# A change to a kernel

A Trainium2 kernel in raw Bass. Each change is traced through the code before it is run; then its result is given, and at the end why.

## The inputs

From the reference program:

~~~python
kernel_name = 'mk_vit_tower_d1_tok_img768_r4_859951'
~~~

The reference program's inputs, by name, type and shape:

~~~text
x: float32 [16, 3, 112, 112]
L0_tok_conv_w: float32 [192, 3, 16, 16]
L0_tok_conv_b: float32 [192]
L0_tok_pos_table: float32 [1024, 192]
L0_attn_W_Q: float32 [12, 192, 64]
L0_attn_b_Q: float32 [12, 64]
L0_attn_W_K: float32 [12, 192, 64]
L0_attn_b_K: float32 [12, 64]
L0_attn_W_V: float32 [12, 192, 64]
L0_attn_b_V: float32 [12, 64]
L0_attn_W_O: float32 [12, 64, 192]
L0_attn_b_O: float32 [192]
L0_ffn_gate_w: float32 [8, 192]
L0_ffn_w13: float32 [8, 1024, 192]
L0_ffn_w2: float32 [8, 192, 512]
L0_ffn_norm_w: float32 [8, 192]
~~~

## The kernel

This version passes the check below. Parts that the changes do not touch are left out, as marked.

~~~python
from contextlib import ExitStack
import numpy as np
import concourse.bass as bass
from concourse import mybir
IMAGES, CHANNELS, SIDE, PATCH = 16, 3, 112, 16
PER_SIDE = SIDE // PATCH
TOK = PER_SIDE * PER_SIDE
D = 192
DA, DR = 128, 64
HEADS, DH = 12, 64
QKV = HEADS * DH
HP = HEADS // 2
EXPERTS, TOPK, HID = 8, 2, 512
N = IMAGES * TOK
CAP = -(-5 * TOPK * N // (4 * EXPERTS))
GRID = 32
PT = 2 * TOK
PAIRS = IMAGES // 2
PH = 4
SLOT = 64
EVEN = TOK + 1
KC = CHANNELS * PATCH * PATCH // 128
STRIDE = 256
EROWS = (CAP + 1) // 2
EC = 2 * EROWS
JT = HID // 128
XW = D + 4
LAID = 112
ONCHIP = ((EXPERTS - 2, 0), (EXPERTS - 2, 1), (EXPERTS - 1, 0), (EXPERTS - 1, 1))
PARTS = 2
QUARTERS = 4
FAR = float(1 << 20)
LN_EPS, RMS_EPS = 1e-5, 1e-6
RMS_GAIN, RMS_BIAS = 1.0 + RMS_EPS / 4, LN_EPS * RMS_EPS / 4
IGNORE = -100000.0
def vit_block(nc, patches, conv_w, w_qkv, w_o, w13, w2, by_column, by_row, before, masking, blank, zeros, numbers, out):
    f32, f32r, bf16, u32 = mybir.dt.float32, mybir.dt.float32r, mybir.dt.bfloat16, mybir.dt.uint32
    ALU, ACT, AX = mybir.AluOpType, mybir.ActivationFunctionType, mybir.AxisListType
    slots = nc.dram_tensor("slots", [EXPERTS * STRIDE, XW], f32, kind="Internal").ap()
    parts = nc.dram_tensor("parts", [TOPK * N + EXPERTS * STRIDE, D], f32, kind="Internal").ap()
    with ExitStack() as ctx:
        def sb(name, shape, dt=f32):
            return ctx.enter_context(nc.sbuf_tensor(name, shape, dt))
        def sem(name):
            return ctx.enter_context(nc.semaphore(name))
        convw = sb("convw", [128, KC, D])
        raw = sb("raw", [128, 3 * 2 * QKV])
        wqkv = sb("wqkv", [128, 3, 2, 2, QKV], f32r)
        wo = sb("wo", [128, HP, D])
        columns = sb("columns", [128, 128 + 3 * HP + 2 * EXPERTS])
        ident = columns[:, 0:128]
        bq, bk, bv = (columns[:, 128 + w * HP:128 + (w + 1) * HP] for w in range(3))
        gatew = columns[0:D // 2, 128 + 3 * HP:128 + 3 * HP + 2 * EXPERTS].rearrange("q (c e) -> q c e", c=2)
        rowwise = sb("rowwise", [PT, 3 * D + TOPK * EXPERTS + 2 * TOPK * PAIRS])
        posb, convb, bo = (rowwise[:, w * D:(w + 1) * D] for w in range(3))
        eno = rowwise[:, 3 * D:3 * D + TOPK * EXPERTS].rearrange("q (k e) -> q k e", k=TOPK)
        tno = rowwise[:, 3 * D + TOPK * EXPERTS:].rearrange("q (p k c) -> q p k c", k=TOPK, c=2)
        earlier = sb("earlier", [PT, PT], bf16)
        ones = sb("ones", [PT, PT], bf16)
        masks = sb("masks", [128, 128 + 3 * PT], bf16)
        identb, causal = masks[:, 0:128], masks[:, 128:128 + 3 * PT]
        mhalf = sb("mhalf", [PT, 2])
        mean = sb("mean", [D // 2, D // 2])
        gatec = sb("gatec", [D // 2, 2, EXPERTS])
# ... lines 65 to 68 left out
        yA = sb("yA", [128, 2, PH, 128], f32r)
        yR = sb("yR", [128, PH, 128], f32r)
        qT = sb("qT", [128, HP, PH, 2, SLOT])
        kT = sb("kT", [128, HP, PH, 2, TOK])
        v = sb("v", [128, PH, QKV])
        stats = sb("stats", [PT, 2, 6])
        mv = sb("mv", [PT, 2, 2])
        ve = sb("ve", [PT, 2])
        rstd = sb("rstd", [PT, 2])
        sm = sb("sm", [128, 2, HEADS, TOK])
        prob = sb("prob", [128, 2, HEADS, SLOT])
        smax = sb("smax", [128, HEADS])
        ssum = sb("ssum", [128, 2, HEADS])
        srec = sb("srec", [128, 2, HEADS])
        probT = sb("probT", [128, HP, 2, TOK])
        zs = sb("zs", [128, 2, HP, PT])
        bvx = sb("bvx", [128, HP, PT])
        h2 = sb("h2", [PT, PH, D])
        h2T = sb("h2T", [D // 2, 2, PT])
        stats2 = sb("stats2", [PT, 2, 6])
        mv2 = sb("mv2", [PT, 2, 2])
        ve2 = sb("ve2", [PT, 2, 2])
        scale2 = sb("scale2", [PT, PH, 2])
        shift2 = sb("shift2", [PT, PH, 2])
        bscale = sb("bscale", [PT, PH, 2])
        row = sb("row", [PT, 2, TOPK, XW])
        top = sb("top", [PT, 2, 8])
        topi = sb("topi", [PT, 2, 8], u32)
        oneh = sb("oneh", [PT, 2, TOPK, EXPERTS])
        both = sb("both", [PT, 2, EXPERTS], bf16)
        seen = sb("seen", [PT, EXPERTS], bf16)
        gap = sb("gap", [PT, 2])
        ratio = sb("ratio", [PT, 2])
        picked = sb("picked", [PT, TOPK, EXPERTS])
        place = sb("place", [PT, TOPK])
        far = sb("far", [PT, TOPK])
        first = sb("first", [PT, 2, TOPK])
        slotf = sb("slotf", [PT, TOPK])
        slot = sb("slot", [PT, PH, TOPK], u32)
        wsum = sb("wsum", [PT, 1])
        share = sb("share", [PT, 2, TOPK])
        csum = sb("csum", [PT, 1])
        base = sb("base", [PT, PAIRS, D])
        W13 = 2 * HID
        RAW = 2 * W13 + 2
        raw13 = [raw[:, j * RAW:(j + 1) * RAW] for j in range(2)]
        wsp = wqkv[:].rearrange("q w s c n -> q (w s c n)")[:, 0:8 * W13].rearrange("q (j s c n) -> q j s c n", j=2, s=2, c=2)
        cwe = sb("cwe", [EROWS, EXPERTS, 2])
        toke = sb("toke", [EROWS, EXPERTS, 2], u32)
        zeA = sb("zeA", [128, 2, 2, EC], f32r)
        zeR = sb("zeR", [128, 2, EC], f32r)
        tokens_row = sb("tokens_row", [EROWS, N])
        member = sb("member", [EROWS, len(ONCHIP), N], f32r)
        yo = sb("yo", [EROWS, len(ONCHIP), 2, D], f32r)
        xflat = xp[:].rearrange("p a c t -> p (a c t)")
        w2s = xflat[:, 0:2 * JT * D].rearrange("p (j t d) -> p j t d", j=2, t=JT)
        xe = xflat[:, 2 * JT * D:2 * JT * D + 4 * XW].rearrange("p (j r d) -> p j r d", j=2, r=2)
        vflat = v[:].rearrange("p a n -> p (a n)")
        hT = vflat[:, 0:2 * JT * EC].rearrange("p (j t n) -> p j t n", j=2, t=JT)
        sg = vflat[:, 2 * JT * EC:2 * JT * EC + 4 * EC].rearrange("p (k n) -> p k n", k=4)
        qflat = qT[:].rearrange("p a b c d -> p (a b c d)")
        ye = qflat[:, 0:4 * D].rearrange("p (j r d) -> p j r d", j=2, r=2)
        part = sb("part", [PT, TOPK, PAIRS, D])
        ps = ctx.enter_context(nc.psum_tensor("ps", [128, 8, 512], f32))
        ld_columns, ld_rowwise, ld_before, ld_masks, ld_wo, zeroed = (sem(x) for x in ("ld_columns", "ld_rowwise", "ld_before", "ld_masks", "ld_wo", "zeroed"))
        ld_conv = [sem(f"ld_conv{j}") for j in range(2)]
        ld_x = [sem(f"ld_x{p}") for p in range(PH)]
        ld_qkv = [sem(f"ld_qkv{w}") for w in range(3)]
        ld_w = [sem(f"ld_w{j}") for j in range(2)]
        ld_d = [sem(f"ld_d{j}") for j in range(2)]
        ld_e = [sem(f"ld_e{j}") for j in range(2)]
        y_zeroed, all_zeroed, filler_ready = (sem(x) for x in ("y_zeroed", "all_zeroed", "filler_ready"))
        conv_done, yt_done, v_done, qk_done = (sem(x) for x in ("conv_done", "yt_done", "v_done", "qk_done"))
        s_done, pt_done, z_done, wo_done = (sem(x) for x in ("s_done", "pt_done", "z_done", "wo_done"))
        h2t_done, lg_done, before_done = (sem(x) for x in ("h2t_done", "lg_done", "before_done"))
        h_ready, mv_ready, rstd_ready, y_ready, hb_ready = (sem(x) for x in ("h_ready", "mv_ready", "rstd_ready", "y_ready", "hb_ready"))
        yhi_ready, ylo_ready, v_ready, q_ready = (sem(x) for x in ("yhi_ready", "ylo_ready", "v_ready", "q_ready"))
        k_ready, whi_ready, wlo_ready = (sem(x) for x in ("k_ready", "whi_ready", "wlo_ready"))
        sm_ready, exp_ready, p_ready = (sem(x) for x in ("sm_ready", "exp_ready", "p_ready"))
        pt_ready, z_ready = (sem(x) for x in ("pt_ready", "z_ready"))
        h2_ready, mv2_ready, scale2_ready, index_ready = (sem(x) for x in ("h2_ready", "mv2_ready", "scale2_ready", "index_ready"))
        h2T_ready, row_ready, bscale_ready = (sem(x) for x in ("h2T_ready", "row_ready", "bscale_ready"))
        bvx_ready, bo_done, bo_ready = (sem(x) for x in ("bvx_ready", "bo_done", "bo_ready"))
        both_ready, gap_ready, ratio_ready = (sem(x) for x in ("both_ready", "gap_ready", "ratio_ready"))
        before_read, slot_ready, seen_ready, base_ready = (sem(x) for x in ("before_read", "slot_ready", "seen_ready", "base_ready"))
        scattered = [[sem(f"scattered{a}{k}") for k in range(TOPK)] for a in range(2)]
        dve_seq, pool_seq = sem("dve_seq"), sem("pool_seq")
        et_done, gu_done, down_done = sem("et_done"), sem("gu_done"), sem("down_done")
        zehi_ready, zelo_ready, sg_ready, hT_ready = (sem(x) for x in ("zehi_ready", "zelo_ready", "sg_ready", "hT_ready"))
        ehi_ready, elo_ready, toke_ready, ye_ready = (sem(x) for x in ("ehi_ready", "elo_ready", "toke_ready", "ye_ready"))
        sent = [[sem(f"sent{j}{r}") for r in range(2)] for j in range(2)]
        ld_numbers = sem("ld_numbers")
        ld_part = [[sem(f"ld_part{k}{b}") for b in range(PARTS)] for k in range(TOPK)]
        member_ready, yohi_ready, yolo_ready, combined = (sem(x) for x in ("member_ready", "yohi_ready", "yolo_ready", "combined"))
        out_ready, stored = sem("out_ready"), sem("stored")
        CA = KC // 2
        FIRST, LAST = range(PH), range(PH, PAIRS)
        block = ctx.enter_context(nc.Block())
        def conv_bank(p):
            return PH + p if p < PH else 6
        def yt_bank(p):
            return p if p < PH else 7 if p < PAIRS - 2 else p % 2
        STEPS = range(-2, PAIRS + 3)
        def in_pairs(p):
            return 0 <= p < PAIRS
        def embedded(s):
            return (s + PH + 2,) if -2 <= s < 2 else ()
        def quarter(t, b):
            n = PAIRS // QUARTERS
            return t[b * n * PT:(b + 1) * n * PT, :].rearrange("(p q) d -> q p d", q=PT)
        def quarter_of(t, b):
            n = PAIRS // QUARTERS
            return t[:, b * n:(b + 1) * n, :]
        def all_sent(engine):
            for j in range(2):
                for r in range(2):
                    engine.wait_ge(sent[j][r], 16 * (EXPERTS // 2 - 1))
        def load_part(engine, k, b):
            n = PAIRS // PARTS
            rows_ = parts[k * N + b * n * PT:k * N + (b + 1) * n * PT, :]
            engine.dma_start(part[:, k, b * n:(b + 1) * n, :], rows_.rearrange("(p q) d -> q p d", q=PT)).then_inc(ld_part[k][b], 16)
        @block.sync
        def _(sp):
            def load_w13(e, j):
                sp.dma_start(raw13[j], w13[e]).then_inc(ld_w[j], 16)
            def load_w2(e, j):
                sp.dma_start(w2s[:, j], w2[e]).then_inc(ld_d[j], 16)
            def load_slots(e, j):
                sp.dma_start(xe[:, j], slots[bass.ds(e * STRIDE, STRIDE), :].rearrange("(p two) d -> p two d", two=2)).then_inc(ld_e[j], 16)
            sp.dma_start(convw[:, 0:CA], conv_w[:, 0:CA]).then_inc(ld_conv[0], 16)
            sp.dma_start(xp[:, 0], patches[0]).then_inc(ld_x[0], 16)
            sp.dma_start(convw[:, CA:KC], conv_w[:, CA:KC]).then_inc(ld_conv[1], 16)
            for p in FIRST[1:]:
                sp.dma_start(xp[:, p], patches[p]).then_inc(ld_x[p], 16)
            for w in range(3):
                sp.dma_start(raw[:, w * 2 * QKV:(w + 1) * 2 * QKV], w_qkv[w]).then_inc(ld_qkv[w], 16)
            for p in FIRST:
                sp.wait_ge(conv_done, p + 1)
                sp.dma_start(xp[:, p], patches[PH + p]).then_inc(ld_x[p], 16)
            sp.dma_start(wo[:], w_o).then_inc(ld_wo, 16)
            for e in range(EXPERTS):
                sp.dma_start(slots[e * STRIDE:(e + 1) * STRIDE, :], blank[e * STRIDE:(e + 1) * STRIDE, :]).then_inc(zeroed, 16)
            sp.dma_start(parts[0:TOPK * N, :].rearrange("(q n) d -> q (n d)", q=LAID), zeros).then_inc(zeroed, 16)
            sp.wait_ge(wlo_ready, 3)
            for j in range(2):
                load_w13(j, j)
            sp.wait_ge(conv_done, PAIRS)
            for j in range(2):
                load_w2(j, j)
            sp.dma_start(tokens_row[:], numbers).then_inc(ld_numbers, 16)
            for a in range(2):
                for k in range(TOPK):
                    sp.wait_ge(scattered[a][k], 16 * PAIRS // 2)
            load_slots(0, 0)
            load_slots(1, 1)
            for e in range(EXPERTS - 2):
                j = e % 2
                sp.wait_ge(elo_ready, e + 1)
                sp.wait_ge(zelo_ready, e + 1)
                load_w13(e + 2, j)
                sp.wait_ge(et_done, e + 1)
                sp.wait_ge(toke_ready, e + 1)
                load_slots(e + 2, j)
                if e >= 1:
                    sp.wait_ge(down_done, 2 * e)
                    load_w2(e + 1, 1 - j)
            sp.wait_ge(down_done, 2 * (EXPERTS - 2))
            load_w2(EXPERTS - 1, 1)
            all_sent(sp)
            for b in range(PARTS):
                for k in range(TOPK):
                    load_part(sp, k, b)
            for b in range(QUARTERS):
                sp.wait_ge(out_ready, b + 1)
                sp.dma_start(quarter(out, b), quarter_of(base, b)).then_inc(stored, 16)
            sp.wait_ge(stored, 16 * QUARTERS)
        @block.tensor
        def _(pe):
            mm = nc.tensor.matmul
            def conv(p):
                pe.wait_ge(ld_x[p % PH], 16 * (1 + p // PH))
                if p >= PH:
                    pe.wait_ge(h_ready, p)
                if p == PAIRS - 1:
                    pe.wait_ge(h2T_ready, 1)
                for c in range(KC):
                    if p == 0 and c % CA == 0:
                        pe.wait_ge(ld_conv[c // CA], 16)
                    last = mm(ps[0:PT, conv_bank(p), 0:D], xp[:, p % PH, c, :], convw[:, c, :], start=(c == 0), stop=(c == KC - 1))
                last.then_inc(conv_done, 1)
            def transpose_y(p):
                bank = yt_bank(p)
                pe.wait_ge(y_ready, p + 1)
                if p == PH:
                    pe.wait_ge(h_ready, PH)
                    pe.wait_ge(bo_ready, 1)
                elif p == PH + 1:
                    pe.wait_ge(ylo_ready, p)
                elif p > PH:
                    pe.wait_ge(sm_ready, PH)
                nc.tensor.transpose(ps[:, bank, 0:PT], y[:, p % 2, 0:DA], ident[0:PT, 0:PT])
                nc.tensor.transpose(ps[0:DR, bank, 128:128 + PT], y[:, p % 2, DA:D], ident[0:PT, 0:PT]).then_inc(yt_done, 1)
            def values(p):
                pe.wait_ge(wlo_ready, 3)
                pe.wait_ge(ylo_ready, p + 1)
                if p >= 1:
                    pe.wait_ge(pt_ready, p)
                q = p % PH
                for j in range(2):
                    c = slice(384 * j, 384 * (j + 1))
                    o = ps[:, 2 + j, 0:384]
                    mm(o, yA[:, 0, q, :], wqkv[:, 2, 0, 0, c], start=True, stop=False)
                    mm(o, yA[:, 0, q, :], wqkv[:, 2, 1, 0, c], start=False, stop=False)
                    mm(o, yA[:, 1, q, :], wqkv[:, 2, 0, 0, c], start=False, stop=False)
                    mm(o, yR[:, q, :], wqkv[:, 2, 0, 1, c], start=False, stop=False)
                    last = mm(o, yR[:, q, :], wqkv[:, 2, 1, 1, c], start=False, stop=True)
                last.then_inc(v_done, 1)
            def queries_keys(half):
                pe.wait_ge(ylo_ready, PH * (half + 1))
                for n in range(2 * HP):
                    w, hp = n // HP, n % HP
                    if half and n == 2:
                        pe.wait_ge(z_ready, PH - 1)
                    if not half and hp == 0:
                        pe.wait_ge(wlo_ready, w + 1)
                    if n >= 4:
                        if n - 4 < HP:
# ... lines 296 to 300 left out
                    def tokens(t):
                        return t.rearrange("p a (i s) -> p (a i) s", i=2)[:, :, 0:EVEN]
                    mm(o, wqkv[:, w, 0, 0, c], tokens(yA[:, 0]), start=True, stop=False)
                    mm(o, wqkv[:, w, 0, 0, c], tokens(yA[:, 1]), start=False, stop=False)
                    mm(o, wqkv[:, w, 1, 0, c], tokens(yA[:, 0]), start=False, stop=False)
                    mm(o, wqkv[:, w, 0, 1, c], tokens(yR[:]), start=False, stop=False)
                    mm(o, wqkv[:, w, 1, 1, c], tokens(yR[:]), start=False, stop=True).then_inc(qk_done, 1)
            def scores(p):
                if p >= 1:
                    pe.wait_ge(sm_ready, p)
                for hp in range(HP):
# ... lines 312 to 315 left out
                    if hp % 3 == 0:
                        mm(ps[:, hp // 3, 0:3 * PT], identb, causal, start=True, stop=False)
                    for i in range(2):
                        c = (hp % 3) * PT + i * TOK
                        for a in range(2):
                            r = slice(DH * a, DH * (a + 1))
                            last = mm(ps[r, hp // 3, c:c + TOK], qT[r, hp, p % PH, i, :], kT[r, hp, p % PH, i, :], start=False, stop=(hp % 3 == 2 and i == 1))
                last.then_inc(s_done, 1)
            def transpose_p(p):
                pe.wait_ge(p_ready, p + 1)
                pe.wait_ge(v_ready, p + 1)
                for hp in range(HP):
                    last = nc.tensor.transpose(ps[:, 2 + hp // 3, (hp % 3) * 128:(hp % 3 + 1) * 128],
                                               prob[:, p % 2, 2 * hp:2 * hp + 2].rearrange("p a t -> p (a t)"), ident[:])
                last.then_inc(pt_done, 1)
            def outputs(p):
                pe.wait_ge(pt_ready, p + 1)
                if p >= 1:
                    pe.wait_ge(z_ready, p)
                for hp in range(HP):
                    for i in range(2):
                        r = slice(SLOT * i, SLOT * (i + 1))
                        for a in range(2):
                            hd = 2 * hp + a
                            last = mm(ps[DH * a:DH * (a + 1), 4 + i, hp * TOK:(hp + 1) * TOK], v[r, p % PH, DH * hd:DH * (hd + 1)], probT[r, hp, a, :],
                                      start=True, stop=True)
                last.then_inc(z_done, 1)
            def project(p):
                pe.wait_ge(z_ready, p + 1)
                if p >= 1:
                    pe.wait_ge(h2T_ready, p)
                pe.wait_ge(h_ready, PAIRS - 1 if p == 0 else PAIRS)
                for c in range(HP):
                    last = mm(ps[0:PT, 6, 0:D], zs[:, p % 2, c, :], wo[:, c, :], start=(c == 0), stop=(c == HP - 1))
                last.then_inc(wo_done, 1)
            def transpose_h2(p):
                pe.wait_ge(h2_ready, p + 1)
                for c in range(2):
                    last = nc.tensor.transpose(ps[0:D // 2, 6, 256 + c * PT:256 + (c + 1) * PT], h2[:, p % PH, c * D // 2:(c + 1) * D // 2], ident[0:PT, 0:PT])
                last.then_inc(h2t_done, 1)
            def logits(p):
                pe.wait_ge(h2T_ready, p + 1)
                if p >= 1:
                    pe.wait_ge(before_read, p)
                else:
                    pe.wait_ge(ylo_ready, PH + 2)
                for c in range(2):
                    last = mm(ps[0:PT, 7, 256:256 + EXPERTS], h2T[:, c, :], gatec[:, c, :], start=(c == 0), stop=(c == 1))
                last.then_inc(lg_done, 1)
            def count_before(p):
                pe.wait_ge(both_ready, p + 1)
                if p >= 1:
                    pe.wait_ge(seen_ready, p)
                mm(ps[0:PT, 7, 264:264 + EXPERTS], earlier[:], both[:, p % 2, :], start=True, stop=False)
                mm(ps[0:PT, 7, 264:264 + EXPERTS], ones[:], seen[:], start=False, stop=True).then_inc(before_done, 1)
            def bias_values():
                pe.wait_ge(ld_wo, 16)
                pe.wait_ge(bvx_ready, 1)
                pe.wait_ge(h_ready, PH)
                for c in range(HP):
                    mm(ps[0:PT, 7, 0:D], bvx[:, c, :], wo[:, c, :], start=(c == 0), stop=(c == HP - 1))
                for c in range(2):
                    last = mm(ps[0:D // 2, 7, 256:256 + EXPERTS], mean[:], gatew[:, c, :], start=(c == 0), stop=(c == 1))
                last.then_inc(bo_done, 1)
            def keep_busy(n, bank):
                for _ in range(n):
                    mm(ps[:, bank, :], filler[:, 0:128], filler[:], start=True, stop=True)
            pe.wait_ge(filler_ready, 1)
            keep_busy(8, 0)
# ... lines 385 to 430 left out
            def transpose_x(e, j):
                for r in range(2):
                    c = r * EROWS
                    nc.tensor.transpose(ps[:, j, c:c + EROWS], xe[0:EROWS, j, r, 0:DA], ident[0:EROWS, 0:EROWS])
                    last = nc.tensor.transpose(ps[0:DR, j, EC + c:EC + c + EROWS], xe[0:EROWS, j, r, DA:D], ident[0:EROWS, 0:EROWS])
                last.then_inc(et_done, 1)
            def gate_up(e):
                j = e % 2
                pe.wait_ge(zehi_ready, e + 1)
                pe.wait_ge(elo_ready, e + 1)
                for jt in range(JT):
                    if e >= 1:
                        pe.wait_ge(hT_ready, JT * (e - 1) + jt + 1)
                    for u in range(2):
# ... lines 445 to 452 left out
                        last = mm(o, wsp[:, j, 1, 1, w], zeR[:, j, :], start=False, stop=True)
                    last.then_inc(gu_done, 1)
            def down(e):
                j = e % 2
                pe.wait_ge(hT_ready, JT * (e + 1))
                pe.wait_ge(ld_d[j], 16 * (e // 2 + 1))
                for r in range(2):
# ... lines 460 to 463 left out
                    for jt in range(JT):
                        last = mm(ps[0:EROWS, 6 + r, 0:D], hT[:, j, jt, r * EROWS:(r + 1) * EROWS], w2s[:, j, jt, :],
                                  start=(jt == 0), stop=(jt == JT - 1))
                    last.then_inc(down_done, 1)
            for e in range(2):
                pe.wait_ge(ld_e[e], 16)
                transpose_x(e, e)
            keep_busy(4, 2)
            def combine(i):
                pe.wait_ge(member_ready, i + 1)
                pe.wait_ge(yolo_ready, i + 1)
                if i == 0:
                    pe.wait_ge(zelo_ready, EXPERTS)
                    pe.wait_ge(hT_ready, JT * (EXPERTS - 1) + 2)
                for p in range(PAIRS):
                    o = ps[0:PT, p // 2, (p % 2) * D:(p % 2 + 1) * D]
                    mm(o, member[:, i, p * PT:(p + 1) * PT], yo[:, i, 0, :], start=(i == 0 and p % 2 == 0), stop=False)
                    last = mm(o, member[:, i, p * PT:(p + 1) * PT], yo[:, i, 1, :], start=False, stop=(i == len(ONCHIP) - 1 and p % 2 == 1))
                    if i == len(ONCHIP) - 1 and p % 2:
                        last.then_inc(combined, 1)
            gate_up(0)
            for e in range(EXPERTS - 2):
# ... lines 486 to 498 left out
        def _(act):
            A = nc.scalar.activation
# ... lines 501 to 504 left out
            def y_hi(p):
                act.wait_ge(yt_done, p + 1)
                q, bank = p % PH, yt_bank(p)
                A(yA[:, 0, q, :].rearrange("q (i s) -> q i s", i=2)[:, :, 0:TOK], ps[:, bank, 0:PT].rearrange("q (i t) -> q i t", i=2), ACT.Copy)
                A(yR[0:DR, q, :].rearrange("q (i s) -> q i s", i=2)[:, :, 0:TOK], ps[0:DR, bank, 128:128 + PT].rearrange("q (i t) -> q i t", i=2),
                  ACT.Copy).then_inc(yhi_ready, 1)
            def queries_keys(half, some):
                for n in some:
                    w, hp = n // HP, n % HP
                    act.wait_ge(qk_done, 2 * HP * half + n + 1)
                    o = ps[:, (0, 1, 4, 5)[n % 4], 0:2 * PH * EVEN].rearrange("p (s t) -> p s t", t=EVEN)
                    if not w:
                        A(qT[:, hp].rearrange("q a i s -> q (a i) s")[:, :, 0:TOK], o[:, :, 0:TOK], ACT.Identity,
                          bias=bq[:, hp:hp + 1]).then_inc(q_ready, 1)
            def split_qkv(w):
                act.wait_ge(ld_qkv[w], 16)
                A(wqkv[:, w, 0].rearrange("q c n -> q (c n)"), raw[:, 2 * QKV * w:2 * QKV * (w + 1)], ACT.Copy).then_inc(whi_ready, 1)
            def diagonal(p):
                act.wait_ge(pt_done, p + 1)
                if p >= 1:
                    act.wait_ge(z_done, p)
                A(probT[:].rearrange("k (b h) a t -> k b (h a) t", b=2), ps[:, 2:4, 0:384].rearrange("k b (h q) -> k b h q", q=SLOT)[:, :, :, 0:TOK],
                  ACT.Copy).then_inc(pt_ready, 1)
            def weigh_second(p):
                act.wait_ge(gap_ready, p + 1)
                if p >= 2:
                    act.wait_ge(bscale_ready, p - 1)
                act.wait_ge(scale2_ready, p + 1)
                A(ratio[:, p % 2:p % 2 + 1], gap[:, p % 2:p % 2 + 1], ACT.Exp, scale=scale2[:, p % PH, 0:1]).then_inc(ratio_ready, 1)
            def exponentials(p):
                act.wait_ge(sm_ready, p + 1)
                if p >= 2:
                    act.wait_ge(pt_done, p - 1)
                A(prob[:, p % 2, :, 0:TOK], sm[:, p % 2], ACT.Exp, scale=DH ** -0.5).then_inc(exp_ready, 1)
            def values(p):
                act.wait_ge(v_done, p + 1)
                A(v[:, p % PH, :].rearrange("r (j n) -> r j n", j=2), ps[:, 2:4, 0:384], ACT.Copy).then_inc(v_ready, 1)
            def outputs(p):
                act.wait_ge(z_done, p + 1)
                if p >= 2:
                    act.wait_ge(wo_done, p - 1)
                A(zs[:, p % 2].rearrange("q h (i t) -> q i h t", i=2), ps[:, 4:6, 0:HP * TOK].rearrange("q i (h t) -> q i h t", t=TOK), ACT.Copy).then_inc(z_ready, 1)
            def rows(p):
                act.wait_ge(scale2_ready, p + 1)
                if p == 0:
                    act.wait_ge(ld_rowwise, 16)
                if p >= 2:
                    for k in range(TOPK):
                        act.wait_ge(scattered[p % 2][k], 16 * (p // 2))
                A(row[:, p % 2, :, 0:D], h2[:, p % PH, None, :].to_broadcast([PT, TOPK, D]), ACT.Identity, scale=scale2[:, p % PH, 1:2],
                  bias=shift2[:, p % PH, 1:2])
                A(row[:, p % 2, :, D + 1:D + 3], tno[:, p], ACT.Copy).then_inc(row_ready, 1)
            def transposed_h2(p):
                act.wait_ge(h2t_done, p + 1)
                if p >= 1:
                    act.wait_ge(lg_done, p)
                A(h2T[:], ps[0:D // 2, 6, 256:256 + 2 * PT].rearrange("q (c t) -> q c t", c=2), ACT.Copy).then_inc(h2T_ready, 1)
            def bases_of(p):
                act.wait_ge(bscale_ready, p + 1)
                A(base[:, p, :], h2[:, p % PH, :], ACT.Identity, scale=bscale[:, p % PH, 0:1], bias=bscale[:, p % PH, 1:2]).then_inc(base_ready, 1)
            def split_hi(e, c):
                j = e % 2
                if c == 0:
                    act.wait_ge(ld_w[j], 16 * (e // 2 + 1))
                A(wsp[:, j, 0, c, :], raw13[j][:, c * W13:(c + 1) * W13], ACT.Copy).then_inc(ehi_ready, 1)
            split_qkv(0)
            act.wait_ge(y_zeroed, 1)
# ... lines 572 to 579 left out
            queries_keys(0, range(HP))
            A(bvx[:], bv[:, :, None].to_broadcast([128, HP, PT]), ACT.Copy).then_inc(bvx_ready, 1)
            for s in STEPS:
                if in_pairs(s):
                    diagonal(s)
                if s in (0, 1, 2):
                    y_hi(PH + s)
                if in_pairs(s - 2):
                    rows(s - 2)
                if s in (PAIRS - 2, PAIRS - 1):
                    split_hi(s - PAIRS + 2, 0)
                if in_pairs(s + 2) and s != PH - 2:
                    exponentials(s + 2)
                if in_pairs(s + 1):
                    values(s + 1)
                if s == PH - 2:
                    y_hi(PAIRS - 1)
                if in_pairs(s):
                    outputs(s)
                if s == PAIRS:
                    split_hi(1, 1)
                if in_pairs(s - 1):
                    transposed_h2(s - 1)
                if in_pairs(s - 2):
                    weigh_second(s - 2)
                if in_pairs(s - 3):
                    bases_of(s - 3)
                if s == PAIRS - 2:
                    split_hi(0, 1)
                if s == PH - 2:
                    queries_keys(1, range(HP))
                    exponentials(s + 2)
            def x_hi(e):
                j = e % 2
                act.wait_ge(et_done, e + 1)
                A(zeA[:, j, 0, :], ps[:, j, 0:EC], ACT.Copy, scale=raw13[j][:, 2 * W13:2 * W13 + 1])
                A(zeR[0:DR, j, :], ps[0:DR, j, EC:2 * EC], ACT.Copy, scale=raw13[j][0:DR, 2 * W13 + 1:2 * W13 + 2]).then_inc(zehi_ready, 1)
            def silu(e, jt):
                act.wait_ge(gu_done, JT * e + jt + 1)
                if e >= 1:
                    act.wait_ge(hT_ready, JT * (e - 1) + jt + 1)
                A(sg[:, jt, :], ps[:, 2 + jt, 0:EC], ACT.Silu).then_inc(sg_ready, 1)
            def weigh(e):
                j = e % 2
                act.wait_ge(toke_ready, e + 1)
                for r in range(2):
                    act.wait_ge(down_done, 2 * e + r + 1)
                    if (e, r) in ONCHIP:
                        A(yo[:, ONCHIP.index((e, r)), 0, :], ps[0:EROWS, 6 + r, 0:D], ACT.Copy, scale=cwe[:, e, r:r + 1]).then_inc(yohi_ready, 1)
                        continue
                    if e >= 2:
                        act.wait_ge(sent[j][r], 16 * (e // 2))
                    A(ye[0:EROWS, j, r, :], ps[0:EROWS, 6 + r, 0:D], ACT.Copy, scale=cwe[:, e, r:r + 1]).then_inc(ye_ready, 1)
            for e in range(2):
                x_hi(e)
# ... lines 635 to 648 left out
        def _(pool):
            P = nc.gpsimd
# ... lines 651 to 662 left out
            def power(out_, tmp, in_, scale, eps):
                nonlocal n
                P.tensor_scalar(tmp, in_, scale, eps, ALU.mult, ALU.add).then_inc(pool_seq, 1)
                n += 1
                pool.wait_ge(pool_seq, n)
                return P.tensor_tensor(out_, tmp, mhalf[:, 0:1], ALU.pow)
            def norm(p):
                a = slice(p % 2, p % 2 + 1)
                pool.wait_ge(mv_ready, p + 1)
                power(rstd[:, a], ve[:, a], mv[:, p % 2, 1:2], 1.0, LN_EPS).then_inc(rstd_ready, 1)
            def scales2(p):
                nonlocal n
                a, q = p % 2, p % PH
                pool.wait_ge(mv2_ready, p + 1)
                P.tensor_scalar(ve2[:, a, 0:1], mv2[:, a, 1:2], 1.0, LN_EPS, ALU.mult, ALU.add).then_inc(pool_seq, 1)
                P.tensor_scalar(ve2[:, a, 1:2], mv2[:, a, 1:2], RMS_GAIN, RMS_BIAS, ALU.mult, ALU.add).then_inc(pool_seq, 1)
                P.tensor_scalar(shift2[:, q, 0:1], mv2[:, a, 0:1], -1.0, 0.0, ALU.mult, ALU.add).then_inc(pool_seq, 1)
                pool.wait_ge(pool_seq, n + 3)
                P.tensor_tensor(scale2[:, q, :], ve2[:, a, :], mhalf[:], ALU.pow).then_inc(pool_seq, 1)
                n += 4
                pool.wait_ge(pool_seq, n)
                P.tensor_tensor(shift2[:, q, 1:2], shift2[:, q, 0:1], scale2[:, q, 1:2], ALU.mult).then_inc(scale2_ready, 1)
            def biased(p):
                pool.wait_ge(y_ready, p + 1)
                pool.wait_ge(bo_ready, 1)
                P.tensor_tensor(h[:, p, :], h[:, p, :], bo[:], ALU.add).then_inc(hb_ready, 1)
            def scatter(p):
                pool.wait_ge(row_ready, p + 1)
                pool.wait_ge(slot_ready, p + 1)
                if p == 0:
                    pool.wait_ge(zeroed, 16 * (EXPERTS + 1))
                for k in range(TOPK):
                    P.indirect_dma_start(slots, bass.IndirectOffsetOnAxis(slot[:, p % PH, k:k + 1], 0), row[:, p % 2, k, :], None,
                                         bounds_check=EXPERTS * STRIDE - 1, oob_is_err=False).then_inc(scattered[p % 2][k], 16)
            for p in FIRST:
                norm(p)
# ... lines 699 to 719 left out
        def _(dve):
            V = nc.vector
            n = 0
            def mark(ins):
                nonlocal n
                n += 1
                ins.then_inc(dve_seq, 1)
                return n
            def then(ins):
                dve.wait_ge(dve_seq, mark(ins))
            def embed(p):
                dve.wait_ge(conv_done, p + 1)
                V.tensor_tensor(h[:, p, :], ps[0:PT, conv_bank(p), 0:D], posb[:], ALU.add).then_inc(h_ready, 1)
                dve.wait_ge(h_ready, p + 1)
                then(V.bn_stats(stats[:, p % 2, :], h[:, p, :]))
                V.bn_aggr(mv[:, p % 2, :], stats[:, p % 2, :]).then_inc(mv_ready, 1)
            def norm(p):
                dve.wait_ge(rstd_ready, p + 1)
                if p >= 2:
                    dve.wait_ge(yt_done, p - 1)
                V.tensor_scalar(y[:, p % 2, :], h[:, p, :], mv[:, p % 2, 0:1], rstd[:, p % 2:p % 2 + 1], ALU.subtract, ALU.mult).then_inc(y_ready, 1)
            def y_lo(p):
                dve.wait_ge(yhi_ready, p + 1)
                q, bank = p % PH, yt_bank(p)
                def two(t):
                    return t.rearrange("q (i s) -> q i s", i=2)
                V.tensor_tensor(two(yA[:, 1, q, :])[:, :, 0:TOK], two(ps[:, bank, 0:PT]), two(yA[:, 0, q, :].bitcast(f32))[:, :, 0:TOK], ALU.subtract)
                V.tensor_tensor(two(yR[DR:128, q, :])[:, :, 0:TOK], two(ps[0:DR, bank, 128:128 + PT]), two(yR[0:DR, q, :].bitcast(f32))[:, :, 0:TOK],
                                ALU.subtract).then_inc(ylo_ready, 1)
            def keys(half, some):
                for hp in some:
                    m = HP + hp
                    dve.wait_ge(qk_done, 2 * HP * half + m + 1)
                    o = ps[:, (0, 1, 4, 5)[m % 4], 0:2 * PH * EVEN].rearrange("q (s t) -> q s t", t=EVEN)
                    V.tensor_scalar(kT[:, hp].rearrange("q p i t -> q (p i) t"), o[:, :, 0:TOK], bk[:, hp:hp + 1], None, ALU.add).then_inc(k_ready, 1)
            def soften(p):
                a = p % 2
                masked = ps[:, 0:2, 0:3 * PT].rearrange("q b (h t) -> q b h t", t=TOK)
                largest = smax[:].rearrange("q (b h) -> q b h", b=2)
                dve.wait_ge(s_done, p + 1)
                then(V.reduce_max(largest, masked, AX.X))
                if p >= 2:
                    dve.wait_ge(exp_ready, p - 1)
                V.tensor_tensor(sm[:, a].rearrange("q (b h) t -> q b h t", b=2), masked, largest[:, :, :, None].to_broadcast([128, 2, 6, TOK]),
                                ALU.subtract).then_inc(sm_ready, 1)
            def normalise(p):
                a = p % 2
                dve.wait_ge(exp_ready, p + 1)
                then(V.reduce_sum(ssum[:, a, :], prob[:, a, :, 0:TOK], AX.X))
                then(V.reciprocal(srec[:, a, :], ssum[:, a, :]))
                V.tensor_tensor(prob[:, a, :, 0:TOK], prob[:, a, :, 0:TOK], srec[:, a, :, None].to_broadcast([128, HEADS, TOK]), ALU.mult).then_inc(p_ready, 1)
            def residual_and_choose(p, r):
                a = r % 2
                lg = ps[0:PT, 7, 256:256 + EXPERTS]
                if in_pairs(p):
                    dve.wait_ge(wo_done, p + 1)
                    dve.wait_ge(hb_ready, p + 1)
                    if p >= PH:
                        dve.wait_ge(base_ready, p - PH + 1)
                    V.tensor_tensor(h2[:, p % PH, :], ps[0:PT, 6, 0:D], h[:, p, :], ALU.add).then_inc(h2_ready, 1)
                if in_pairs(r):
                    dve.wait_ge(lg_done, r + 1)
                    largest = mark(V.max(top[:, a, :], lg))
                if in_pairs(p):
                    dve.wait_ge(h2_ready, p + 1)
                    if p >= 2:
                        dve.wait_ge(scale2_ready, p - 1)
                    moments = mark(V.bn_stats(stats2[:, p % 2, :], h2[:, p % PH, :]))
                if in_pairs(r):
                    dve.wait_ge(dve_seq, largest)
                    if r >= 2:
                        dve.wait_ge(ratio_ready, r - 1)
                    V.tensor_scalar(gap[:, a:a + 1], top[:, a, 1:2], top[:, a, 0:1], None, ALU.subtract).then_inc(gap_ready, 1)
                    V.max_index(topi[:, a, :], top[:, a, :], lg).then_inc(index_ready, 1)
                if in_pairs(p):
                    dve.wait_ge(dve_seq, moments)
                    V.bn_aggr(mv2[:, p % 2, :], stats2[:, p % 2, :]).then_inc(mv2_ready, 1)
                if in_pairs(r):
                    dve.wait_ge(index_ready, r + 1)
                    if r >= 2:
                        dve.wait_ge(seen_ready, r - 1)
                    onehot = mark(V.tensor_tensor(oneh[:, a], eno[:], topi[:, a, 0:TOPK, None].to_broadcast([PT, TOPK, EXPERTS]), ALU.is_equal))
                    V.tensor_scalar(first[:, a, :], topi[:, a, 0:TOPK], float(STRIDE), None, ALU.mult)
                    dve.wait_ge(dve_seq, onehot)
                    V.tensor_tensor(both[:, a, :], oneh[:, a, 0, :], oneh[:, a, 1, :], ALU.add).then_inc(both_ready, 1)
            def place_rows(r):
                a, q = r % 2, r % PH
                dve.wait_ge(before_done, r + 1)
                V.tensor_tensor(picked[:], oneh[:, a], ps[0:PT, 7, 264:264 + EXPERTS][:, None, :].to_broadcast([PT, TOPK, EXPERTS]), ALU.mult).then_inc(before_read, 1)
                dve.wait_ge(ratio_ready, r + 1)
                total = mark(V.tensor_scalar(wsum[:], ratio[:, a:a + 1], 1.0, None, ALU.add))
                dve.wait_ge(before_read, r + 1)
                placed = mark(V.reduce_sum(place[:], picked[:], AX.X))
                dve.wait_ge(dve_seq, total)
                halves = mark(V.reciprocal(share[:, a, 0:1], wsum[:]))
                dve.wait_ge(dve_seq, placed)
                V.tensor_scalar(far[:], place[:], float(CAP), FAR, ALU.is_ge, ALU.mult)
                slotted = mark(V.tensor_tensor(slotf[:], first[:, a, :], place[:], ALU.add))
                dve.wait_ge(dve_seq, halves)
                shared = mark(V.tensor_scalar(share[:, a, 1:2], ratio[:, a:a + 1], share[:, a, 0:1], None, ALU.mult))
                if r >= 2:
                    for k in range(TOPK):
                        dve.wait_ge(scattered[a][k], 16 * (r // 2))
                dve.wait_ge(dve_seq, slotted)
                filed = mark(V.tensor_tensor(slot[:, q, :], slotf[:], far[:], ALU.add))
                dve.wait_ge(dve_seq, shared)
                V.scalar_tensor_tensor(row[:, a, :, D], place[:], float(CAP), share[:, a, :], ALU.is_lt, ALU.mult).then_inc(slot_ready, 1)
                dve.wait_ge(dve_seq, filed)
                dve.wait_ge(slot_ready, r + 1)
                then(V.reduce_sum(csum[:], row[:, a, :, D], AX.X))
                dve.wait_ge(scale2_ready, r + 1)
                V.tensor_scalar(bscale[:, q, 0:1], csum[:], scale2[:, q, 0:1], 1.0, ALU.mult, ALU.add)
                V.scalar_tensor_tensor(bscale[:, q, 1:2], csum[:], scale2[:, q, 0:1], shift2[:, q, 0:1], ALU.mult, ALU.mult).then_inc(bscale_ready, 1)
            def split_lo(e, half):
                j = e % 2
                dve.wait_ge(ehi_ready, 2 * e + half + 1)
                last = V.tensor_tensor(wsp[:, j, 1, half, :], raw13[j][:, half * W13:(half + 1) * W13], wsp[:, j, 0, half, :].bitcast(f32), ALU.subtract)
                if half:
                    last.then_inc(elo_ready, 1)
            def split_qkv(w, c):
                dve.wait_ge(whi_ready, w + 1)
                last = V.tensor_tensor(wqkv[:, w, 1, c, :], raw[:, (2 * w + c) * QKV:(2 * w + c + 1) * QKV], wqkv[:, w, 0, c, :].bitcast(f32), ALU.subtract)
                if c:
                    last.then_inc(wlo_ready, 1)
            dve.wait_ge(ld_rowwise, 16)
            then(V.tensor_tensor(posb[:], posb[:], convb[:], ALU.add))
# ... lines 846 to 852 left out
            embed(3)
            for p in FIRST[:-1]:
                y_lo(p)
            norm(3)
            split_qkv(0, 1)
            y_lo(3)
            for w in (1, 2):
                for c in range(2):
                    split_qkv(w, c)
            dve.wait_ge(ld_columns, 16)
            dve.wait_ge(all_zeroed, 1)
            keys(0, range(HP))
            for s in STEPS:
                if s == PH - 1:
                    normalise(PH)
                if in_pairs(s - 3):
                    place_rows(s - 3)
                if in_pairs(s + 2) and s != PH - 2:
                    soften(s + 2)
                for p in embedded(s - 1):
                    norm(p)
                if s == -1:
                    dve.wait_ge(bo_done, 1)
                    V.tensor_tensor(bo[:], ps[0:PT, 7, 0:D], bo[:], ALU.add)
                    V.tensor_tensor(gatec[:], gatew, ps[0:D // 2, 7, None, 256:256 + EXPERTS].to_broadcast([D // 2, 2, EXPERTS]), ALU.subtract).then_inc(bo_ready, 1)
                if s in (0, 1, 2):
                    y_lo(PH + s)
                if s == PAIRS - 1:
                    split_lo(0, 0)
                residual_and_choose(s - 1, s - 2)
                if s == PH - 2:
                    y_lo(PAIRS - 1)
                if in_pairs(s + 2) and s != PH - 2:
                    normalise(s + 2)
                for p in embedded(s):
                    embed(p)
                if s == PAIRS - 1:
                    split_lo(0, 1)
                if s == PH - 2:
                    keys(1, range(HP))
                    soften(s + 2)
            def x_lo(e):
                j = e % 2
                dve.wait_ge(ld_e[j], 16 * (e // 2 + 1))
                V.tensor_copy(cwe[:, e, :], xe[0:EROWS, j, :, D])
                V.tensor_copy(toke[:, e, :], xe[0:EROWS, j, :, D + 1]).then_inc(toke_ready, 1)
                dve.wait_ge(zehi_ready, e + 1)
                V.scalar_tensor_tensor(zeA[:, j, 1, :], ps[:, j, 0:EC], raw13[j][:, 2 * W13:2 * W13 + 1], zeA[:, j, 0, :].bitcast(f32), ALU.mult, ALU.subtract)
                V.scalar_tensor_tensor(zeR[DR:128, j, :], ps[0:DR, j, EC:2 * EC], raw13[j][0:DR, 2 * W13 + 1:2 * W13 + 2], zeR[0:DR, j, :].bitcast(f32),
                                       ALU.mult, ALU.subtract).then_inc(zelo_ready, 1)
            def gated(e, jt):
                dve.wait_ge(sg_ready, JT * e + jt + 1)
                V.tensor_tensor(hT[:, e % 2, jt, :], sg[:, jt, :], ps[:, 2 + jt, EC:2 * EC], ALU.mult).then_inc(hT_ready, 1)
            dve.wait_ge(v_done, PAIRS)
            for k in range(TOPK):
# ... lines 908 to 910 left out
            def members(i):
                e, r = ONCHIP[i]
                V.tensor_scalar(member[:, i, :], tokens_row[:], xe[0:EROWS, e % 2, r, D + 2:D + 3], None, ALU.is_equal).then_inc(member_ready, 1)
            def weigh_lo(i):
                e, r = ONCHIP[i]
                dve.wait_ge(yohi_ready, i + 1)
                V.scalar_tensor_tensor(yo[:, i, 1, :], ps[0:EROWS, 6 + r, 0:D], cwe[:, e, r:r + 1], yo[:, i, 0, :].bitcast(f32),
                                       ALU.mult, ALU.subtract).then_inc(yolo_ready, 1)
            for e in range(2):
                x_lo(e)
# ... lines 921 to 946 left out
def kernel(x, L0_tok_conv_w, L0_tok_conv_b, L0_tok_pos_table, L0_attn_W_Q, L0_attn_b_Q, L0_attn_W_K, L0_attn_b_K,
# ... lines 948 to 950 left out
    A = np.asarray
# ... lines 952 to 956 left out
    def rows(a):
        return np.broadcast_to(A(a).reshape(1, -1), (PT, A(a).size))
    def parts(w):
        return np.concatenate([w[:DA], np.concatenate([w[DA:], w[DA:]])], axis=1)
    def qkv(w):
        return parts(A(w).transpose(1, 0, 2).reshape(D, QKV))
    def head_bias(b):
        return A(b).reshape(HP, 128).T
# ... lines 965 to 975 left out
    arrays = {
# ... lines 977 to 983 left out
        "by_row": np.concatenate([pos, rows(L0_tok_conv_b), rows(L0_attn_b_O), rows(np.tile(np.arange(EXPERTS, dtype=np.float32), TOPK)),
                                  number], axis=1),
        "before": np.triu(np.ones((PT, PT), np.float32), 1).astype(mybir.dt.np(mybir.dt.bfloat16)),
        "masking": np.concatenate([np.eye(128), np.tile(causal, (1, 2 * 3))], axis=1).astype(mybir.dt.np(mybir.dt.bfloat16)),
# ... lines 988 to 993 left out
    for name, a in arrays.items():
        feed[name] = np.ascontiguousarray(a)
        args.append(nc.dram_tensor(name, feed[name].shape, mybir.dt.from_np(feed[name].dtype), kind="ExternalInput").ap())
    out = nc.dram_tensor("out", (N, D), mybir.dt.float32, kind="ExternalOutput").ap()
# ... lines 998 to 1001 left out
~~~

## The check

Each version is built for the chip and then run in the instruction-level simulator with its race detector on. The run must end, and the outputs must be finite and agree with the reference within bounds. A version can fail by a data race, a semaphore race, a deadlock, NaN or inf, wrong values, a read of memory that it has not written, or a refusal by the build. The simulator fills memory that was never written with NaN and refuses most reads of bytes that still belong to an earlier tile.

## Change 1, to the kernel above

~~~diff
--- before.py
+++ after.py
@@ -46,7 +46,7 @@
         convw = sb("convw", [128, KC, D])
         raw = sb("raw", [128, 3 * 2 * QKV])
         wqkv = sb("wqkv", [128, 3, 2, 2, QKV], f32r)
-        wo = sb("wo", [128, HP, D])
+        wos = sb("wos", [128, 2, HP, D], f32r)
         columns = sb("columns", [128, 128 + 3 * HP + 2 * EXPERTS])
         ident = columns[:, 0:128]
         bq, bk, bv = (columns[:, 128 + w * HP:128 + (w + 1) * HP] for w in range(3))
@@ -81,7 +81,7 @@
         ssum = sb("ssum", [128, 2, HEADS])
         srec = sb("srec", [128, 2, HEADS])
         probT = sb("probT", [128, HP, 2, TOK])
-        zs = sb("zs", [128, 2, HP, PT])
+        zs = sb("zs", [128, 2, 2, HP, PT], f32r)
         bvx = sb("bvx", [128, HP, PT])
         h2 = sb("h2", [PT, PH, D])
         h2T = sb("h2T", [D // 2, 2, PT])
@@ -111,6 +111,7 @@
         base = sb("base", [PT, PAIRS, D])
         W13 = 2 * HID
         RAW = 2 * W13 + 2
+        wo = raw[:, 0:HP * D].rearrange("q (c d) -> q c d", c=HP)
         raw13 = [raw[:, j * RAW:(j + 1) * RAW] for j in range(2)]
         wsp = wqkv[:].rearrange("q w s c n -> q (w s c n)")[:, 0:8 * W13].rearrange("q (j s c n) -> q j s c n", j=2, s=2, c=2)
         cwe = sb("cwe", [EROWS, EXPERTS, 2])
@@ -145,7 +146,7 @@
         yhi_ready, ylo_ready, v_ready, q_ready = (sem(x) for x in ("yhi_ready", "ylo_ready", "v_ready", "q_ready"))
         k_ready, whi_ready, wlo_ready = (sem(x) for x in ("k_ready", "whi_ready", "wlo_ready"))
         sm_ready, exp_ready, p_ready = (sem(x) for x in ("sm_ready", "exp_ready", "p_ready"))
-        pt_ready, z_ready = (sem(x) for x in ("pt_ready", "z_ready"))
+        pt_ready, zhi_ready, z_ready, wohi_ready, wo_ready = (sem(x) for x in ("pt_ready", "zhi_ready", "z_ready", "wohi_ready", "wo_ready"))
         h2_ready, mv2_ready, scale2_ready, index_ready = (sem(x) for x in ("h2_ready", "mv2_ready", "scale2_ready", "index_ready"))
         h2T_ready, row_ready, bscale_ready = (sem(x) for x in ("h2T_ready", "row_ready", "bscale_ready"))
         bvx_ready, bo_done, bo_ready = (sem(x) for x in ("bvx_ready", "bo_done", "bo_ready"))
@@ -205,11 +206,14 @@
             for p in FIRST:
                 sp.wait_ge(conv_done, p + 1)
                 sp.dma_start(xp[:, p], patches[PH + p]).then_inc(ld_x[p], 16)
-            sp.dma_start(wo[:], w_o).then_inc(ld_wo, 16)
+            sp.wait_ge(wlo_ready, 1)
+            sp.dma_start(wo, w_o).then_inc(ld_wo, 16)
             for e in range(EXPERTS):
                 sp.dma_start(slots[e * STRIDE:(e + 1) * STRIDE, :], blank[e * STRIDE:(e + 1) * STRIDE, :]).then_inc(zeroed, 16)
             sp.dma_start(parts[0:TOPK * N, :].rearrange("(q n) d -> q (n d)", q=LAID), zeros).then_inc(zeroed, 16)
             sp.wait_ge(wlo_ready, 3)
+            sp.wait_ge(wo_ready, 1)
+            sp.wait_ge(bo_done, 1)
             for j in range(2):
                 load_w13(j, j)
             sp.wait_ge(conv_done, PAIRS)
@@ -342,11 +346,15 @@
                 last.then_inc(z_done, 1)
             def project(p):
                 pe.wait_ge(z_ready, p + 1)
+                if p == 0:
+                    pe.wait_ge(wo_ready, 1)
                 if p >= 1:
                     pe.wait_ge(h2T_ready, p)
                 pe.wait_ge(h_ready, PAIRS - 1 if p == 0 else PAIRS)
                 for c in range(HP):
-                    last = mm(ps[0:PT, 6, 0:D], zs[:, p % 2, c, :], wo[:, c, :], start=(c == 0), stop=(c == HP - 1))
+                    mm(ps[0:PT, 6, 0:D], zs[:, p % 2, 0, c, :], wos[:, 0, c, :], start=(c == 0), stop=False)
+                    mm(ps[0:PT, 6, 0:D], zs[:, p % 2, 0, c, :], wos[:, 1, c, :], start=False, stop=False)
+                    last = mm(ps[0:PT, 6, 0:D], zs[:, p % 2, 1, c, :], wos[:, 0, c, :], start=False, stop=(c == HP - 1))
                 last.then_inc(wo_done, 1)
             def transpose_h2(p):
                 pe.wait_ge(h2_ready, p + 1)
@@ -543,7 +551,7 @@
                 act.wait_ge(z_done, p + 1)
                 if p >= 2:
                     act.wait_ge(wo_done, p - 1)
-                A(zs[:, p % 2].rearrange("q h (i t) -> q i h t", i=2), ps[:, 4:6, 0:HP * TOK].rearrange("q i (h t) -> q i h t", t=TOK), ACT.Copy).then_inc(z_ready, 1)
+                A(zs[:, p % 2, 0].rearrange("q h (i t) -> q i h t", i=2), ps[:, 4:6, 0:HP * TOK].rearrange("q i (h t) -> q i h t", t=TOK), ACT.Copy).then_inc(zhi_ready, 1)
             def rows(p):
                 act.wait_ge(scale2_ready, p + 1)
                 if p == 0:
@@ -592,6 +600,9 @@
                     exponentials(s + 2)
                 if in_pairs(s + 1):
                     values(s + 1)
+                if s == -2:
+                    act.wait_ge(ld_wo, 16)
+                    A(wos[:, 0], wo, ACT.Copy).then_inc(wohi_ready, 1)
                 if s == PH - 2:
                     y_hi(PAIRS - 1)
                 if in_pairs(s):
@@ -768,6 +779,10 @@
                 then(V.reduce_sum(ssum[:, a, :], prob[:, a, :, 0:TOK], AX.X))
                 then(V.reciprocal(srec[:, a, :], ssum[:, a, :]))
                 V.tensor_tensor(prob[:, a, :, 0:TOK], prob[:, a, :, 0:TOK], srec[:, a, :, None].to_broadcast([128, HEADS, TOK]), ALU.mult).then_inc(p_ready, 1)
+            def outputs_lo(p):
+                dve.wait_ge(zhi_ready, p + 1)
+                V.tensor_tensor(zs[:, p % 2, 1].rearrange("q h (i t) -> q i h t", i=2), ps[:, 4:6, 0:HP * TOK].rearrange("q i (h t) -> q i h t", t=TOK),
+                                zs[:, p % 2, 0].rearrange("q h (i t) -> q i h t", i=2).bitcast(f32), ALU.subtract).then_inc(z_ready, 1)
             def residual_and_choose(p, r):
                 a = r % 2
                 lg = ps[0:PT, 7, 256:256 + EXPERTS]
@@ -865,10 +880,15 @@
             for s in STEPS:
                 if s == PH - 1:
                     normalise(PH)
+                if in_pairs(s - 1):
+                    outputs_lo(s - 1)
                 if in_pairs(s - 3):
                     place_rows(s - 3)
                 if in_pairs(s + 2) and s != PH - 2:
                     soften(s + 2)
+                if s == -2:
+                    dve.wait_ge(wohi_ready, 1)
+                    V.tensor_tensor(wos[:, 1], wo, wos[:, 0].bitcast(f32), ALU.subtract).then_inc(wo_ready, 1)
                 for p in embedded(s - 1):
                     norm(p)
                 if s == -1:
~~~

### Trace

1. The hunks in order.
 - `wo` (its own SBUF tensor) becomes `wos` [128, 2, HP, D] f32r.
 - `zs` gains a hi/lo axis and becomes f32r.
 - `wo` becomes a view of `raw[:, 0:1152]`.
 - New semaphores: `zhi_ready`, `wohi_ready`, `wo_ready`.
 - sync: `wlo_ready` 1 before the `wo` load; `wo_ready` 1 and `bo_done` 1 before `load_w13`.
 - tensor: `project` waits `wo_ready` and runs three matmuls per c into bank 6.
 - scalar: `outputs` writes `zs[:, p % 2, 0]` from banks 4 and 5 and increments `zhi_ready`; the s == -2 trip writes `wos[:, 0]`.
 - vector: new `outputs_lo` writes `zs[:, p % 2, 1]` and increments `z_ready`; called with s - 1. The s == -2 trip writes `wos[:, 1]`.

2. Does the `wo` load overwrite `raw` before `split_qkv(0)` is through? The view covers columns 0 to 1151; w = 0 of the QKV weights covers 0 to 1535. ACT reads it and increments `whi_ready`. DVE waits for that, reads c = 0 and c = 1, and increments `wlo_ready` on c = 1. Sync waits `wlo_ready` 1, and VectorE is strict FIFO. Columns 1536 and up, for w = 1 and 2, are untouched. The load is ordered.

3. Does `load_w13(0)` overwrite `wo` too early? `raw13[0]` is columns 0 to 2049. The readers of `wo` are the ACT copy, the DVE subtract and `bias_values`. `wo_ready` 1 covers DVE and, through `wohi_ready`, ACT; `bo_done` 1 comes from the last matmul of `bias_values`, and the Trainium skill's TensorE page says matmuls complete in program order. All three readers are covered.

4. Can the s == -2 additions block? ACT runs `exponentials(0)`, which needs `sm_ready` 1 from `soften(0)`, and DVE runs that before its wait on `wohi_ready`. ACT then waits `ld_wo` 16, which sync issues after `wlo_ready` 1, incremented by DVE before STEPS. ACT copies, DVE subtracts, then `normalise(0)` finds `exp_ready` 1. No cycle here.

5. Operand legality. `zs[:, p % 2, 0, c, :]` is 128 by 98 f32r and `wos[:, 0, c, :]` is 128 by 192 f32r, so both operands of each matmul are f32r, with the output 98 by 192 in bank 6. The group starts at c = 0 on the first matmul and stops on the third matmul of c = 5. `outputs_lo` has one PSUM input and one SBUF input, legal for VectorE; its three views are all [128, 2, 6, 49]. Dropping the lo by lo product loses only a second-order term.

6. Space: growth is 4608 bytes for `wos` over `wo` and 4704 for `zs`, 9312 per partition. The printed allocations after the change add to about 193,300 bytes. Lines 65 to 68 (at least `xp`, `h`, `y`, `filler`) are left out. Inferred from their uses, these are 9408, 6144, 1536 and 1024 or 2048 bytes, giving 211,412 or 212,436 against about 212,800. The margin is thin, and the exact total cannot be formed, so no refusal is shown.

7. First trips of the z chain. ACT at s = 0 runs `outputs(0)` after `z_done` 1 and sets `zhi_ready` to 1. DVE at s = 1 begins with `outputs_lo(0)`, setting `z_ready` to 1. `project(0)` can then run, and `residual_and_choose(0, -1)`, later in DVE's s = 1, meets `wo_done` 1. ACT's s = 1 gives `zhi_ready` 2, and DVE at s = 2 runs `outputs_lo(1)`, so `z_ready` is 2. `outputs(p)` on the PE waits `z_ready` p, which protects banks 4 and 5 against both readers. ACT and DVE do not read together, since DVE waits `zhi_ready`. The early trips hold.

8. The middle trip s = PH - 2 = 2 needs a closer look: who else waits on `z_ready`? In `queries_keys(half)` on the PE stands `if half and n == 2: pe.wait_ge(z_ready, PH - 1)`, which is 3, before bank 4 is reused. Before the change, ACT's `outputs(2)` at s = 2 supplied that third increment, ahead of its own `queries_keys(1, range(HP))` in the same trip. Now the only printed incrementer is `outputs_lo`: p = 0 at s = 1, p = 1 at s = 2, p = 2 at s = 3.

9. What must DVE finish at s = 2 before reaching s = 3? The trip ends with `if s == PH - 2: keys(1, range(HP))`. Its first pass has m = 6 and waits `qk_done` at 2 * 6 * 1 + 6 + 1 = 19. The first half of `queries_keys` gives 12, and the second half's n = 0 and n = 1 give 14. The PE then stands at n = 2 for `z_ready` 3. That count needs `outputs_lo(2)`, behind `keys(1, ...)` on the same in-order DVE queue. So PE waits for DVE and DVE waits for PE.

10. Could left-out lines break the cycle? Lines 296 to 300, inside the PE's `queries_keys`, come after the n == 2 wait. The PE's call order in 385 to 430 is not shown, but whatever it is, `qk_done` 19 can come only from half 1 past n = 2, and that wait is printed. All printed `z_ready` increments are the DVE's, and the old ACT increment was replaced. The cycle holds on every schedule.

11. Remaining places. ACT at s = 2 also stops in `queries_keys(1, ...)`: n = 0 and 1 pass at `qk_done` 13 and 14, and n = 2 waits for 15. For the last pair, `outputs_lo(7)` falls at s = 8, before `residual_and_choose(7, 6)`, which would be in order if reached. `zs` reuse by ACT at p >= 2 waits `wo_done` p - 1, which follows both matmul readers and the DVE writer through `z_ready`.

12. Weighing. The aliasing of `wo` onto `raw` closes by `wlo_ready`, `wo_ready` and `bo_done`. The SBUF total is close to the limit but not shown to exceed it. The certain fault is the cycle at s = 2: PE on `z_ready` 3, DVE on `qk_done` 19, with `outputs_lo(2)` behind it. The forecast is a hang before any output is stored.

Verdict before the run: it deadlocks (chance of passing: 3 in 100).

### Result

The version deadlocked.

~~~text
DeadlockException: Deadlock detected!
simulate(): machine quiescent with 51 timeline(s) still parked — deadlock:
  core 0 I-2021: parked on SemWait { wait: SyncWait { sync_type: semaphore, id: 127, ant_name: Some("qk_done"), wait_mode: sem_ge_imm, wait_value: Some(15), wait_reg: None }, receive_overhead_ns: 8 }
  core 0 I-2437: parked on SemWait { wait: SyncWait { sync_type: semaphore, id: 169, ant_name: Some("slot_ready"), wait_mode: sem_ge_imm, wait_value: Some(1), wait_reg: None }, receive_overhead_ns: 8 }
  core 0 I-2835: parked on SemWait { wait: SyncWait { sync_type: semaphore, id: 127, ant_name: Some("qk_done"), wait_mode: sem_ge_imm, wait_value: Some(19), wait_reg: None }, receive_overhead_ns: 7 }
[cut]
~~~

## Trying a fix

Steps 8 to 10 found it. `qk_done` 19 is the vector engine's first `keys(1, ...)` wait; `qk_done` 15 is ACT's stop from step 11. `slot_ready` 1 waits for `place_rows(0)` at s = 3, downstream. The cut list hides the PE's line. Repair: `outputs_lo(2)` must precede `keys(1, ...)`, once only.

~~~diff
--- before.py
+++ after.py
@@ -881,5 +881,5 @@
                 if s == PH - 1:
                     normalise(PH)
-                if in_pairs(s - 1):
+                if in_pairs(s - 1) and s != PH - 1:
                     outputs_lo(s - 1)
                 if in_pairs(s - 3):
@@ -910,4 +910,5 @@
                     split_lo(0, 1)
                 if s == PH - 2:
+                    outputs_lo(s)
                     keys(1, range(HP))
                     soften(s + 2)
~~~

ACT runs `outputs(2)` before its own second-half `queries_keys`, so `zhi_ready` reaches 3 without `qk_done` 15. The vector engine then raises `z_ready` to 3 and the PE passes n == 2. Skipping the call at s = 3 keeps eight increments in order of p. No allocation changes. The remaining risk is a second fault after s = 2, where the PE's call order is not printed and the run never reached. Chance of passing: 87 in 100.

The patched version passed the check.

The run confirms the cure: the cycle is gone, and no second fault showed after s = 2 (simulator only; not run on a chip). The split of `zs` and `wo` is kept. For pair 2 it gives up the one-trip delay, so `keys(1, ...)` now waits for ACT's `outputs(2)`. A call directly after `y_lo(PAIRS - 1)` would give the vector engine the same order, since nothing printed between the two places runs at s = 2. The two hunks were not tested apart.

## Why change 1 failed

The deciding rule, from the code, is that a wait must not need an increment queued behind a wait that depends on it. Before the change ACT protected these lines: its `outputs(2)` gave the third `z_ready` increment ahead of its own `queries_keys(1, ...)`. VectorE is strict FIFO (Trainium skill, TensorE page), so a chip would hang too (not run).

The trace in hindsight. Steps 8 and 9 decided it and hold; the growth of 9312 bytes in step 6 also recounts.

Step 6 inferred the sizes of `xp`, `h`, `y` and `filler` from unseen lines. The simulator ran, so the build's space check is settled for this version. Step 10 described lines 296 to 300 unseen, but rested the cycle on the printed n == 2 wait, and the run bears it out.

Steps 2 and 3 closed the aliasing of `wo` on `raw` by the code; the patched version keeps those lines and passed. The trace named no second fault, and the patched version showed none.

To carry over. When a semaphore's increment moves to another engine or to a later place in a queue, find every wait on it, including those outside the stage being edited, and check that the new increment is not queued behind a wait which needs that waiter to go on first, directly or through other engines.
